# Gated WKV cross-attention followed by a gated GELU feed-forward layer

A Trainium2 kernel in raw Bass, and a series of changes to it. Each change is traced through the code, then its result is given.

For each of four batches the kernel normalises `x`, runs a WKV recurrence over 16 units of 128 channels by 512 tokens, adds the gated result to `xT`, normalises again and applies two matrix products with a GELU between them. A batch has 128 slots: slots 0 to 63 hold the 64 groups of the first product, slots 64 to 127 the quarters of the 16 groups of the second, and the front work of later units is woven into these slots. Weights are split into a high and a low fp16 part in the first batch, stored to `parts_dram` in 16 steps of four pieces, and reloaded into the two halves of `W`. Every engine walks the same slot list, and counting semaphores such as `mm_done`, `w_stored`, `w_landed`, `x2_done` and `saved` order the engines and the transfers.

## The inputs

The reference program's inputs, by name, type and shape:

~~~text
x: float32 [4, 1024, 1024]
ctx_2048: float32 [4, 1024, 1024]
g_xattn: float32 [1]
g_ffn: float32 [1]
L0_xattn_w: float32 [1024]
L0_xattn_u: float32 [1024]
L0_ffn_W0: float32 [4096, 1024]
L0_ffn_bias0: float32 [4096]
L0_ffn_W1: float32 [1024, 4096]
L0_ffn_bias1: float32 [1024]
~~~

## The kernel

This version passes the check below.

~~~python
from contextlib import ExitStack
import numpy as np
import concourse.bass as bass
from concourse import mybir
ALU = mybir.AluOpType
ACT = mybir.ActivationFunctionType
F32 = mybir.dt.float32
F16 = mybir.dt.float16
P = 128
B, L, H, N = 4, 1024, 1024, 4096
CB = H // P
TILES = L // P
HALF = 512
HT = HALF // P
UNITS = 2 * CB
NB = N // P
Q = 4
STEPS = NB // Q
GROUPS1 = 2 * NB
GROUPS = GROUPS1 + 2 * CB
SLOTS = 4 * NB
BANKS = 3
RING1, RING2 = 5, 3
EPS = 1e-5
W_SCALE = 1024.0
U_MAX = 88.0
SEED = 1e-30
UNIT_SLOT = {}
LN1_SLOT = {}
LN2_SLOT = {}
def place_front():
    for i, k in enumerate((5, 6, 9, 12, 14, 17, 20, 22)):
        UNIT_SLOT[CB + i] = k
    for i, k in enumerate((37, 38, 41, 44, 46, 49, 52, 54, 64, 65, 68, 71, 73, 76, 79, 81)):
        UNIT_SLOT[UNITS + i] = k
    for i in range(HT):
        LN1_SLOT[HT + i] = 1 + i
        LN1_SLOT[2 * HT + i] = 33 + i
        LN1_SLOT[3 * HT + i] = 60 + i
        LN2_SLOT[HT + i] = (27 + i, 29 + i)
    for i in range(TILES):
        LN2_SLOT[TILES + i] = (88 + 2 * i, 90 + 2 * i)
    for i in range(HT):
        LN1_SLOT[2 * TILES + i] = 107 + i
    for b in (1, 2):
        at, n, T = SLOTS * b, UNITS * (b + 1), TILES * (b + 1)
        for i, k in enumerate((1, 4, 8, 12, 16, 20, 24, 28, 37, 40, 44, 48, 52, 56, 60, 64)):
            UNIT_SLOT[n + i] = at + k
        for i in range(HT):
            LN1_SLOT[T + HT + i] = at + 33 + i
            if b + 2 < B:
                LN1_SLOT[T + TILES + i] = at + 119 + i
        for i in range(TILES):
            LN2_SLOT[T + i] = (at + 72 + 6 * i, at + 75 + 6 * i)
place_front()
UNITS_AT = {k: [n for n in UNIT_SLOT if UNIT_SLOT[n] == k] for k in set(UNIT_SLOT.values())}
LN1_AT = {k: T for T, k in LN1_SLOT.items()}
X2T_AT = {k[0]: T for T, k in LN2_SLOT.items()}
X2_AT = {k[1]: T for T, k in LN2_SLOT.items()}
def group_of(b, k):
    if k < GROUPS1:
        return GROUPS * b + k
    return GROUPS * b + GROUPS1 + (k - GROUPS1) // Q if k % Q == Q - 1 else None
def ring_slot(g):
    if g < NB:
        return g % RING1, g // RING1
    slot = (g - NB) % RING2
    return slot, (g - NB) // RING2 + len(range(slot, NB, RING1))
def build(nc, x, xT, vT, g_xattn, g_ffn, w, u, wrow, w0, bias0, w1, bias1, out):
    x2_dram = nc.dram_tensor("x2_dram", (B, CB, P, 2, HALF), F32).ap()
    x2_view = x2_dram.rearrange("b (h c) p u t -> b c u p h t", h=2)
    parts_dram = nc.dram_tensor("parts_dram", (2 * STEPS, P, 2 * Q * 1024), F16).ap()
    with ExitStack() as ctx:
        def sb(name, shape, dt=F32):
            return ctx.enter_context(nc.sbuf_tensor(name, shape, dt))
        def ps(name, shape, dt=F32):
            return ctx.enter_context(nc.psum_tensor(name, shape, dt))
        def sem(name):
            return ctx.enter_context(nc.semaphore(name))
        def sems(name, n=2):
            return [sem(f"{name}{i}") for i in range(n)]
        ident, ident16 = sb("ident", [P, P]), sb("ident16", [P, P], F16)
        gates, tg = sb("gates", [P, 2]), sb("tg", [P, 2])
        power, negt = sb("power", [P, 1]), sb("negt", [P, TILES])
        w_u, wn, decay = sb("w_u", [P, 2, CB]), sb("wn", [P, CB]), sb("decay", [P, CB])
        wp, uu, bonus, shift = sb("wp", [P, CB]), sb("uu", [P, CB]), sb("bonus", [P, CB]), sb("shift", [P, CB])
        grow = sb("grow", [P, H])
        b0, b1 = sb("b0", [P, NB]), sb("b1", [P, CB])
        xin = sb("xin", [P, HT, H])
        stats, mv, rstd = sb("stats", [P, 2, 2, 6]), sb("mv", [P, 2, 2, 2]), sb("rstd", [P, 2, 2, 2])
        xh = sb("xh", [P, H], F16)
        V = sb("V", [P, 2, HALF])
        S = sb("S", [P, 2, 2, HALF + 1])
        state = sb("state", [P, UNITS, 2])
        X2 = sb("X2", [P, UNITS, HALF])
        XT = sb("XT", [P, CB, L], F16)
        DT = sb("DT", [P, NB, L], F16)
        stage = sb("stage", [P, RING2, 1024])
        W = sb("W", [P, 2, 2, Q, 1024], F16)
        e16 = sb("e16", [P, 2, HALF], F16)
        xo = sb("xo", [P, 2, L])
        ring = [stage[:, i, :] for i in range(RING2)] + [xo[:, i, :] for i in range(2)]
        acc = [ps(f"acc{i}", [P, HALF]) for i in range(BANKS)]
        front = [ps(f"front{i}", [P, 2, HALF]) for i in range(2)]
        back = ps("back", [P, CB, P], F16)
        s_const, s_pool0, s_dve0, s_act0 = (sem(f"s_{n}") for n in ("const", "pool0", "dve0", "act0"))
        x_landed, v_landed, xT_landed = sems("x_landed", HT), sems("v_landed"), sems("xT_landed", 4)
        x2_stored, xo_landed, out_stored = sems("x2_stored"), sems("xo_landed"), sems("out_stored")
        wst_landed, w_landed, w_stored = sems("wst_landed", RING1), sems("w_landed"), sems("w_stored")
        bn_done, mv_done, ve_done, rstd_done = (sems(n) for n in ("bn_done", "mv_done", "ve_done", "rstd_done"))
        xn_done, xn_ready, xh_ready = sem("xn_done"), sem("xn_ready"), sem("xh_ready")
        kt_done, e_ready, y_done, x2_done = (sem(n) for n in ("kt_done", "e_ready", "y_done", "x2_done"))
        seeded, ev_done, q_done, p_done, den_done, num_done, rec_done, begun, saved = (
            sem(n) for n in ("seeded", "ev_done", "q_done", "p_done", "den_done", "num_done", "rec_done", "begun",
                             "saved"))
        x2t_done, xt_done, xt_copied = sem("x2t_done"), sem("xt_done"), sem("xt_copied")
        hi_done, ws_done, lo_done = sem("hi_done"), sem("ws_done"), sem("lo_done")
        mm_done, acc_drained, out_added = sem("mm_done"), sem("acc_drained"), sem("out_added")
        block = ctx.enter_context(nc.Block())
        def unit_banks(n):
            if n < CB and n % 3 == 2:
                return acc[0][:, :], acc[1][:, :]
            pair = front[n % 3 if n < CB else n % 2]
            return pair[:, 0, :], pair[:, 1, :]
        def last_stage_of(b):
            return GROUPS * (b + 1)
        def parts_to_w(engine, s):
            engine.dma_start(W[:, s % 2, :, :, :].rearrange("p a q n -> p (a q n)"), parts_dram[s])\
                .then_inc(w_landed[s % 2], 16)
        @block.sync
        def _(sp):
            def load_x(T):
                half, slot = T // HT, T % HT
                if half:
                    sp.wait_ge(kt_done, CB * half)
                sp.dma_start(xin[:, slot, :], x[T]).then_inc(x_landed[slot], 16)
            def load_v(n):
                if n >= 2:
                    sp.wait_ge(ev_done, n - 1)
                sp.dma_start(V[:, n % 2, :], vT[n // UNITS, n % UNITS]).then_inc(v_landed[n % 2], 16)
            def load_xT(n):
                b, i = divmod(n, UNITS)
                if n >= 4:
                    sp.wait_ge(x2_done, n - 3)
                if b:
                    sp.wait_ge(x2t_done, TILES * (b - 1) + HT * (i // CB + 1))
                    sp.wait_ge(x2_stored[(b - 1) % 2], 16 * CB * ((b - 1) // 2 + 1))
                sp.dma_start(X2[:, i, :], xT[b, i]).then_inc(xT_landed[n % 4], 16)
            def store_x2(n):
                b, i = divmod(n, UNITS)
                sp.wait_ge(x2_done, n + 1)
                sp.dma_start(x2_dram[b, i // 2], X2[:, i - 1:i + 1, :]).then_inc(x2_stored[b % 2], 16)
            def load_piece(g):
                slot, n = ring_slot(g)
                if n:
                    sp.wait_ge(lo_done, NB if g < NB + RING2 and g >= NB else g - (RING1 if g < NB else RING2) + 1)
                src = w0[g] if g < NB else w1[g - NB]
                sp.dma_start(ring[slot], src).then_inc(wst_landed[slot], 16)
            def store_piece(g):
                s = g // Q
                sp.wait_ge(lo_done, g + 1)
                sp.dma_start(parts_dram[s].rearrange("p (a q n) -> p a q n", a=2, q=Q)[:, :, g % Q, :],
                             W[:, s % 2, :, g % Q, :]).then_inc(w_stored[s % 2], 16)
            def load_parts(s, groups):
                sp.wait_ge(mm_done, groups)
                parts_to_w(sp, s)
            def load_xo(b, s):
                if b or s >= 2:
                    sp.wait_ge(out_stored[s % 2], 16 * (HT * b + s // 2))
                sp.wait_ge(x2_stored[b % 2], 16 * CB * (b // 2 + 1))
                if b == 0 and s < 2:
                    sp.wait_ge(lo_done, NB)
                sp.dma_start(xo[:, s % 2, :].rearrange("p (h t) -> p h t", h=2), x2_view[b, s // 2, s % 2])\
                    .then_inc(xo_landed[s % 2], 16)
            def store_out(b, s):
                sp.wait_ge(out_added, 2 * CB * b + 2 * (s + 1))
                sp.dma_start(out[b, s], xo[:, s % 2, :]).then_inc(out_stored[s % 2], 16)
            for T in range(HT):
                load_x(T)
            load_v(0)
            load_v(1)
            for n in range(4):
                load_xT(n)
            for g in range(RING1):
                load_piece(g)
            for n in range(CB):
                load_v(n + 2)
                if n < 4:
                    for g in (2 * n, 2 * n + 1):
                        store_piece(g)
                        load_piece(g + RING1)
                load_xT(n + 4)
                if n % 2:
                    store_x2(n)
                if n == 5:
                    for T in range(HT, 2 * HT):
                        load_x(T)
            for b in range(B):
                for k in range(SLOTS):
                    K = SLOTS * b + k
                    if b == 0:
                        if 1 <= k <= NB - 2 * Q:
                            store_piece(k - 1 + 2 * Q)
                            if k - 1 + 2 * Q + RING1 < NB:
                                load_piece(k - 1 + 2 * Q + RING1)
                        if k == NB - Q:
                            sp.wait_ge(w_stored[0], 16 * NB // 2)
                            load_parts(0, NB - Q)
                            sp.wait_ge(w_stored[1], 16 * NB // 2)
                        if k == NB + 2 * Q:
                            for g in range(NB, NB + RING2):
                                load_piece(g)
                        g = None
                        if GROUPS1 - Q < k <= GROUPS1:
                            g = NB + k - GROUPS1 + Q - 1
                        elif GROUPS1 < k <= SLOTS - 2 * Q and (k - GROUPS1 - 1) % (2 * Q) < Q:
                            g = NB + Q * ((k - GROUPS1 - 1) // (2 * Q) + 1) + (k - GROUPS1 - 1) % (2 * Q)
                        if g is not None:
                            if g + RING2 < 2 * NB:
                                load_piece(g + RING2)
                            store_piece(g)
                        if k == SLOTS - 2 * Q:
                            sp.wait_ge(w_stored[0], 16 * NB)
                            sp.wait_ge(w_stored[1], 16 * NB)
                            load_parts(0, group_of(0, k - 1) + 1)
                    for n in UNITS_AT.get(K, ()):
                        if n + 2 < UNITS * B:
                            load_v(n + 2)
                        if n % UNITS < UNITS - 4:
                            load_xT(n + 4)
                        if n % 2 == 0 and n % UNITS and n > CB:
                            store_x2(n - 1)
                        if n % CB == CB - 1 and (n + 1) // CB < 2 * B:
                            for T in range((n + 1) // CB * HT, ((n + 1) // CB + 1) * HT):
                                load_x(T)
                    for n in UNITS_AT.get(K - 4, ()):
                        if n % UNITS == UNITS - 1:
                            store_x2(n)
                    for n in UNITS_AT.get(K + 3, ()):
                        if n % UNITS == 0:
                            for i in range(4):
                                load_xT(n + i)
                    if k >= GROUPS1 - 2 and (k + 2) % (2 * Q) == 0 and k + 2 < SLOTS:
                        load_xo(b, (k + 2 - GROUPS1) // (2 * Q))
                    if k >= GROUPS1 + 2 * Q and k % (2 * Q) == 2:
                        store_out(b, (k - GROUPS1) // (2 * Q) - 1)
                    if b and k == 2:
                        store_out(b - 1, STEPS - 1)
            store_out(B - 1, STEPS - 1)
            for slot in range(2):
                sp.wait_ge(out_stored[slot], 16 * HT * B)
        @block.gpsimd
        def _(pool):
            nc.gpsimd.memset(ident[:, :], 0.0).then_inc(s_pool0, 1)
            nc.gpsimd.memset(power[:, :], -0.5).then_inc(s_pool0, 1)
            nc.gpsimd.iota(negt[:, :], [[-P, TILES]], base=0, channel_multiplier=-1,
                           allow_small_or_imprecise_dtypes=True).then_inc(s_pool0, 1)
            nc.gpsimd.memset(state[:, 0:CB, :], SEED).then_inc(s_pool0, 1)
            pool.wait_ge(s_pool0, 4)
            nc.gpsimd.affine_select(out=ident[:, :], in_=ident[:, :], compare_op=ALU.not_equal, fill=1.0,
                                    base=0, pattern=[[-1, P]], channel_multiplier=1).then_inc(s_pool0, 1)
            pool.wait_ge(s_pool0, 5)
            nc.gpsimd.tensor_copy(ident16[:, :], ident[:, :]).then_inc(s_pool0, 1)
            def rstd_of(i, T):
                pool.wait_ge(ve_done[i], T + 1)
                nc.gpsimd.tensor_tensor(rstd[:, i, T % 2, 1:2], rstd[:, i, T % 2, 0:1], power[:, :], ALU.pow)\
                    .then_inc(rstd_done[i], 1)
            def residual(n):
                pool.wait_ge(y_done, n + 1)
                pool.wait_ge(xT_landed[n % 4], 16 * (n // 4 + 1))
                slot = X2[:, n % UNITS, :]
                nc.gpsimd.tensor_tensor(slot, slot, S[:, n % 2, 1, 0:HALF], ALU.add).then_inc(x2_done, 1)
            def lo_piece(g):
                pool.wait_ge(ws_done, g + 1)
                nc.gpsimd.tensor_tensor(W[:, (g // Q) % 2, 1, g % Q, :], ring[ring_slot(g)[0]],
                                        W[:, (g // Q) % 2, 0, g % Q, :], ALU.subtract).then_inc(lo_done, 1)
            for T in range(HT):
                rstd_of(0, T)
            for n in range(CB):
                if n < 4:
                    lo_piece(2 * n)
                residual(n)
                if n < 4:
                    lo_piece(2 * n + 1)
            for T in range(HT):
                rstd_of(1, T)
            for b in range(B):
                for k in range(SLOTS):
                    K = SLOTS * b + k
                    if K + 1 in LN1_AT:
                        rstd_of(0, LN1_AT[K + 1])
                    if K in X2T_AT:
                        rstd_of(1, X2T_AT[K])
                    for n in UNITS_AT.get(K - 3, ()):
                        residual(n)
                    if b == 0 and 1 <= k <= NB - 2 * Q:
                        lo_piece(k - 1 + 2 * Q)
                    if b == 0 and GROUPS1 - Q <= k < GROUPS1:
                        lo_piece(NB + k - GROUPS1 + Q)
                    if b == 0 and GROUPS1 <= k < SLOTS - 2 * Q and k % (2 * Q) < Q:
                        lo_piece(NB + Q * ((k - GROUPS1) // (2 * Q) + 1) + k % Q)
        @block.scalar
        def _(act):
            for to, src in ((grow[:, :], wrow), (w_u[:, 0, :], w), (w_u[:, 1, :], u), (gates[:, 0:1], g_xattn),
                            (gates[:, 1:2], g_ffn), (b0[:, :], bias0), (b1[:, :], bias1)):
                act.dma_start(to, src).then_inc(s_const, 16)
            act.wait_ge(s_const, 16 * 7)
            act.wait_ge(s_dve0, 3)
            nc.scalar.activation(tg[:, :], gates[:, :], ACT.Tanh).then_inc(s_act0, 1)
            nc.scalar.activation(decay[:, :], wn[:, :], ACT.Exp).then_inc(s_act0, 1)
            act.wait_ge(s_dve0, 5)
            nc.scalar.activation(bonus[:, :], uu[:, :], ACT.Exp).then_inc(s_act0, 1)
            def exps(n):
                act.wait_ge(kt_done, n + 1)
                if n == 0:
                    act.wait_ge(s_dve0, 6)
                bank = unit_banks(n)[0]
                nc.scalar.activation(bank, bank, ACT.Exp, bias=shift[:, n % CB:n % CB + 1]).then_inc(e_ready, 1)
            def copy_xt(T):
                act.wait_ge(xt_done, T + 1)
                tile = T % TILES
                nc.scalar.activation(XT[:, :, P * tile:P * (tile + 1)], back[:, :, :], ACT.Copy)\
                    .then_inc(xt_copied, 1)
            def load_parts(s, groups):
                act.wait_ge(mm_done, groups)
                parts_to_w(act, s)
            def hi_piece(g):
                s = g // Q
                slot, n = ring_slot(g)
                act.wait_ge(wst_landed[slot], 16 * (n + 1))
                if 2 <= s < STEPS:
                    act.wait_ge(mm_done, g - 2 * Q + 1)
                elif s >= STEPS:
                    v = s - STEPS
                    act.wait_ge(mm_done, GROUPS1 - Q * (2 - v) + Q if v < 2 else GROUPS1 + 2 * (v - 1))
                if g % Q == 0 and s >= 2:
                    act.wait_ge(w_stored[s % 2], 16 * Q * (s // 2))
                nc.scalar.activation(W[:, s % 2, 0, g % Q, :], ring[slot], ACT.Copy, scale=W_SCALE)\
                    .then_inc(hi_done, 1)
                act.wait_ge(hi_done, g + 1)
                nc.scalar.activation(ring[slot], ring[slot], ACT.Copy, scale=W_SCALE).then_inc(ws_done, 1)
            def gelu(b, k):
                m = GROUPS * b + k
                half, nb = divmod(k, NB) if b == 0 else (k % 2, k // 2)
                act.wait_ge(mm_done, m + 1)
                nc.scalar.activation(DT[:, nb, HALF * half:HALF * (half + 1)], acc[m % BANKS][:, :], ACT.Gelu,
                                     bias=b0[:, nb:nb + 1], scale=1.0 / W_SCALE).then_inc(acc_drained, 1)
            def round_e(b, g):
                m = GROUPS * b + GROUPS1 + g
                act.wait_ge(mm_done, m + 1)
                if b or g >= 2:
                    act.wait_ge(out_added, 2 * CB * b + g - 1)
                nc.scalar.activation(e16[:, g % 2, :], acc[m % BANKS][:, :], ACT.Identity,
                                     bias=b1[:, g // 2:g // 2 + 1], scale=1.0 / W_SCALE).then_inc(acc_drained, 1)
            for n in range(CB):
                exps(n)
                if n < 4:
                    hi_piece(2 * n)
                    hi_piece(2 * n + 1)
            for T in range(HT):
                copy_xt(T)
            for b in range(B):
                for k in range(SLOTS):
                    K = SLOTS * b + k
                    if (b, k) in ((0, NB), (1, 0)):
                        for slot in range(2):
                            act.wait_ge(w_stored[slot], 16 * NB // 2 if b == 0 else 16 * NB)
                    if b == 0 and NB <= k < 2 * NB - Q and k % Q == 0:
                        load_parts((k - NB) // Q + 1, k)
                    if b and k % (2 * Q) == 0 and not (b == B - 1 and k == SLOTS - 2 * Q):
                        load_parts((k // (2 * Q) + 1) % (2 * STEPS),
                                   GROUPS * b if k == 0 else group_of(b, k - 1) + 1)
                    for n in UNITS_AT.get(K, ()):
                        exps(n)
                    if K in X2_AT:
                        copy_xt(X2_AT[K])
                    if k < GROUPS1:
                        gelu(b, k)
                    elif k % Q == Q - 1:
                        round_e(b, (k - GROUPS1) // Q)
                    if b == 0 and k < NB - 2 * Q:
                        hi_piece(k + 2 * Q)
                    if b == 0 and GROUPS1 - Q - 1 <= k < GROUPS1 - 1:
                        hi_piece(NB + k - GROUPS1 + Q + 1)
                    if b == 0 and GROUPS1 - 1 <= k < SLOTS - 2 * Q - 1 and (k + 1) % (2 * Q) < Q:
                        hi_piece(NB + Q * ((k + 1 - GROUPS1) // (2 * Q) + 1) + (k + 1) % Q)
        @block.vector
        def _(dve):
            def stats_of(i, T, halves, free):
                if T >= 2:
                    dve.wait_ge(free, T - 1)
                if T >= 1:
                    dve.wait_ge(mv_done[i], T)
                for h in range(2):
                    nc.vector.bn_stats(stats[:, i, h, :], halves[h]).then_inc(bn_done[i], 1)
                dve.wait_ge(bn_done[i], 2 * T + 2)
                nc.vector.bn_aggr(mv[:, i, T % 2, :], stats[:, i, :, :].rearrange("p h k -> p (h k)"))\
                    .then_inc(mv_done[i], 1)
                dve.wait_ge(mv_done[i], T + 1)
                nc.vector.tensor_scalar(rstd[:, i, T % 2, 0:1], mv[:, i, T % 2, 1:2], EPS, None, ALU.add)\
                    .then_inc(ve_done[i], 1)
            def stats_x(T):
                dve.wait_ge(x_landed[T % HT], 16 * (T // HT + 1))
                stats_of(0, T, [xin[:, T % HT, 0:HALF], xin[:, T % HT, HALF:H]], xn_done)
            def norm_x(T):
                row = xin[:, T % HT, :]
                dve.wait_ge(rstd_done[0], T + 1)
                nc.vector.tensor_scalar(row, row, mv[:, 0, T % 2, 0:1], rstd[:, 0, T % 2, 1:2],
                                        ALU.subtract, ALU.mult).then_inc(xn_done, 1)
                dve.wait_ge(xn_done, T + 1)
                if T == 0:
                    dve.wait_ge(s_dve0, 2)
                    dve.wait_ge(s_pool0, 6)
                nc.vector.scalar_tensor_tensor(row, grow[:, :], negt[:, T % TILES:T % TILES + 1], row,
                                               ALU.mult, ALU.add).then_inc(xn_ready, 1)
            def post(T):
                dve.wait_ge(x2t_done, T + 1)
                rows = front[T % 2]
                stats_of(1, T, [rows[:, 0, :], rows[:, 1, :]], xh_ready)
                dve.wait_ge(rstd_done[1], T + 1)
                if T:
                    dve.wait_ge(xt_done, T)
                nc.vector.tensor_scalar(xh[:, :], rows[:, :, :].rearrange("p h c -> p (h c)"),
                                        mv[:, 1, T % 2, 0:1], rstd[:, 1, T % 2, 1:2],
                                        ALU.subtract, ALU.mult).then_inc(xh_ready, 1)
            def unit(n):
                b, i, j, c = n // UNITS, n % UNITS, n % 2, n % CB
                E, EV = unit_banks(n)
                S_p, S_q = S[:, j, 0, :], S[:, j, 1, :]
                if n >= 2:
                    dve.wait_ge(x2_done, n - 1)
                dve.wait_ge(v_landed[j], 16 * (n // 2 + 1))
                if i < CB:
                    nc.vector.tensor_scalar(state[:, i, 0:1], V[:, j, 0:1], SEED, None, ALU.mult)\
                        .then_inc(begun, 1)
                    dve.wait_ge(begun, CB * b + i + 1)
                else:
                    dve.wait_ge(saved, CB * b + c + 1)
                nc.vector.tensor_copy(S[:, j, :, 0], state[:, i, :]).then_inc(seeded, 1)
                dve.wait_ge(e_ready, n + 1)
                nc.vector.tensor_tensor(EV, E, V[:, j, :], ALU.mult).then_inc(ev_done, 1)
                dve.wait_ge(seeded, n + 1)
                nc.vector.tensor_tensor_scan(S_q[:, 1:], decay[:, c:c + 1].to_broadcast([P, HALF]), E,
                                             S_q[:, 0:1], ALU.mult, ALU.add).then_inc(q_done, 1)
                dve.wait_ge(ev_done, n + 1)
                nc.vector.tensor_tensor_scan(S_p[:, 1:], decay[:, c:c + 1].to_broadcast([P, HALF]), EV,
                                             S_p[:, 0:1], ALU.mult, ALU.add).then_inc(p_done, 1)
                dve.wait_ge(q_done, n + 1)
                nc.vector.scalar_tensor_tensor(E, E, bonus[:, c:c + 1], S_q[:, 0:HALF], ALU.mult, ALU.add)\
                    .then_inc(den_done, 1)
                dve.wait_ge(p_done, n + 1)
                nc.vector.scalar_tensor_tensor(EV, EV, bonus[:, c:c + 1], S_p[:, 0:HALF], ALU.mult, ALU.add)\
                    .then_inc(num_done, 1)
                if i < CB:
                    nc.vector.tensor_copy(state[:, i + CB, :], S[:, j, :, HALF]).then_inc(saved, 1)
                dve.wait_ge(den_done, n + 1)
                nc.vector.reciprocal(S_q[:, 0:HALF], E).then_inc(rec_done, 1)
                dve.wait_ge(num_done, n + 1)
                dve.wait_ge(rec_done, n + 1)
                nc.vector.scalar_tensor_tensor(S_q[:, 0:HALF], EV, tg[:, 0:1], S_q[:, 0:HALF],
                                               ALU.mult, ALU.mult).then_inc(y_done, 1)
            def add_out(b, g):
                s, half = divmod(g, 2)
                dve.wait_ge(acc_drained, GROUPS * b + GROUPS1 + g + 1)
                dve.wait_ge(xo_landed[s % 2], 16 * (HT * b + s // 2 + 1))
                o = xo[:, s % 2, HALF * half:HALF * (half + 1)]
                nc.vector.scalar_tensor_tensor(o, e16[:, half, :], tg[:, 1:2], o, ALU.mult, ALU.add)\
                    .then_inc(out_added, 1)
            dve.wait_ge(s_const, 16 * 7)
            nc.vector.tensor_scalar(wp[:, :], w_u[:, 0, :], 0.0, None, ALU.max).then_inc(s_dve0, 1)
            nc.vector.tensor_scalar(grow[:, :], grow[:, :], 0.0, None, ALU.max).then_inc(s_dve0, 1)
            nc.vector.tensor_scalar(wn[:, :], w_u[:, 0, :], 0.0, None, ALU.min).then_inc(s_dve0, 1)
            dve.wait_ge(s_dve0, 3)
            nc.vector.tensor_tensor(uu[:, :], w_u[:, 1, :], wp[:, :], ALU.add).then_inc(s_dve0, 1)
            dve.wait_ge(s_dve0, 4)
            nc.vector.tensor_scalar(uu[:, :], uu[:, :], U_MAX, None, ALU.min).then_inc(s_dve0, 1)
            dve.wait_ge(s_dve0, 5)
            nc.vector.tensor_scalar(shift[:, :], uu[:, :], 0.0, -0.5, ALU.max, ALU.mult).then_inc(s_dve0, 1)
            dve.wait_ge(s_pool0, 6)
            stats_x(0)
            for T in range(HT):
                if T + 1 < HT:
                    stats_x(T + 1)
                norm_x(T)
            dve.wait_ge(s_act0, 3)
            for n in range(CB):
                unit(n)
            for T in range(HT):
                post(T)
            for b in range(B):
                for k in range(SLOTS):
                    K = SLOTS * b + k
                    if K + 1 in LN1_AT:
                        stats_x(LN1_AT[K + 1])
                    if K in LN1_AT:
                        norm_x(LN1_AT[K])
                    for n in UNITS_AT.get(K, ()):
                        unit(n)
                    if K in X2T_AT:
                        post(X2T_AT[K])
                    if k > GROUPS1 and k % Q == 1 and k >= GROUPS1 + Q:
                        add_out(b, (k - GROUPS1) // Q - 1)
                    if b and k == 1:
                        add_out(b - 1, 2 * CB - 1)
            add_out(B - 1, 2 * CB - 1)
        @block.tensor
        def _(pe):
            def transpose_piece(n, j):
                c = n % CB
                bank = unit_banks(n)[0]
                return nc.tensor.transpose(bank[:, P * j:P * (j + 1)], xin[:, j, P * c:P * (c + 1)], ident[:, :])
            def unit(n):
                b, i = divmod(n, UNITS)
                if i % CB == 0:
                    pe.wait_ge(xn_ready, TILES * b + HT * (i // CB) + HT)
                    if n:
                        pe.wait_ge(xh_ready, TILES * b if b else HT)
                pe.wait_ge(y_done, n - 1 if n >= CB else n - 2)
                for j in range(HT):
                    mm = transpose_piece(n, j)
                mm.then_inc(kt_done, 1)
            def tokens_x2(T):
                b, tile = divmod(T, TILES)
                h = tile // HT
                pe.wait_ge(x2_done, UNITS * b + CB * (h + 1))
                pe.wait_ge(y_done, UNITS * b + (UNITS if b else CB * (h + 1)))
                if T >= 2:
                    pe.wait_ge(xh_ready, T - 1)
                for c in range(CB):
                    mm = nc.tensor.transpose(front[T % 2][:, c // HT, P * (c % HT):P * (c % HT + 1)],
                                             X2[:, CB * h + c, P * (tile % HT):P * (tile % HT + 1)], ident[:, :])
                mm.then_inc(x2t_done, 1)
            def channels_x2(T):
                pe.wait_ge(xh_ready, T + 1)
                if T:
                    pe.wait_ge(xt_copied, T)
                for c in range(CB):
                    mm = nc.tensor.transpose(back[:, c, :], xh[:, P * c:P * (c + 1)], ident16[:, :])
                mm.then_inc(xt_done, 1)
            def group1(b, k):
                m = GROUPS * b + k
                if b == 0:
                    half, nb = divmod(k, NB)
                    if half == 0:
                        pe.wait_ge(lo_done, nb + 1)
                    elif nb % Q == 0:
                        pe.wait_ge(w_landed[(nb // Q) % 2], 16 * (nb // Q // 2 + 1))
                else:
                    nb, half = divmod(k, 2)
                    if k % (2 * Q) == 0:
                        pe.wait_ge(w_landed[(nb // Q) % 2], 16 * (Q + CB * (b - 1) + nb // Q // 2 + 1))
                if m >= BANKS:
                    pe.wait_ge(acc_drained, m - BANKS + 1)
                for c in range(CB):
                    for part in range(2):
                        mm = nc.tensor.matmul(acc[m % BANKS][:, :], W[:, (nb // Q) % 2, part, nb % Q, P * c:P * (c + 1)],
                                              XT[:, c, HALF * half:HALF * (half + 1)],
                                              start=(c == 0 and part == 0), stop=(c == CB - 1 and part == 1))
                mm.then_inc(mm_done, 1)
            def quarter2(b, k):
                g, q = divmod(k - GROUPS1, Q)
                s, half = divmod(g, 2)
                m = GROUPS * b + GROUPS1 + g
                if b == 0 and half == 0:
                    pe.wait_ge(lo_done, NB + Q * s + q + 1)
                if b and half == 0 and q == 0:
                    pe.wait_ge(w_landed[s % 2], 16 * (Q + CB * (b - 1) + Q + s // 2 + 1))
                if q == 0:
                    pe.wait_ge(acc_drained, m - BANKS + 1)
                if g == 0 and q == Q - 1:
                    pe.wait_ge(acc_drained, GROUPS * b + GROUPS1)
                for c in range(CB):
                    nb = CB * q + c
                    for part in range(2):
                        mm = nc.tensor.matmul(acc[m % BANKS][:, :], W[:, s % 2, part, q, P * c:P * (c + 1)],
                                              DT[:, nb, HALF * half:HALF * (half + 1)],
                                              start=(nb == 0 and part == 0), stop=(nb == NB - 1 and part == 1))
                if q == Q - 1:
                    mm.then_inc(mm_done, 1)
            pe.wait_ge(s_pool0, 6)
            for j in range(HT):
                pe.wait_ge(xn_ready, j + 1)
                for n in range(3):
                    mm = transpose_piece(n, j)
                    if j == HT - 1:
                        mm.then_inc(kt_done, 1)
            for n in range(3, CB):
                unit(n)
            for T in range(HT):
                tokens_x2(T)
                if T:
                    channels_x2(T - 1)
            channels_x2(HT - 1)
            for b in range(B):
                for k in range(SLOTS):
                    K = SLOTS * b + k
                    for n in UNITS_AT.get(K, ()):
                        unit(n)
                    if K in X2_AT:
                        channels_x2(X2_AT[K])
                    if K in X2T_AT:
                        tokens_x2(X2T_AT[K])
                    if k == 0:
                        pe.wait_ge(xt_copied, TILES * (b + 1) if b else HT)
                    if b == 0 and k == NB:
                        pe.wait_ge(xt_copied, TILES)
                    if k < GROUPS1:
                        group1(b, k)
                    else:
                        quarter2(b, k)
def kernel(x, ctx_2048, g_xattn, g_ffn, L0_xattn_w, L0_xattn_u, L0_ffn_W0, L0_ffn_bias0, L0_ffn_W1,
           L0_ffn_bias1):
    import concourse.bacc as bacc
    from concourse.bass_utils import run_bass_kernel_spmd
    def blocks(v, n):
        return np.asarray(v).reshape(n, P).T
    def units(v):
        return np.asarray(v).reshape(B, 2, HALF, CB, P).transpose(0, 1, 3, 4, 2).reshape(B, UNITS, P, HALF)
    arrays = {
        "x": np.asarray(x).reshape(B * TILES, P, H),
        "xT": units(x),
        "vT": units(ctx_2048),
        "g_xattn": np.broadcast_to(np.asarray(g_xattn).reshape(1, 1), (P, 1)),
        "g_ffn": np.broadcast_to(np.asarray(g_ffn).reshape(1, 1), (P, 1)),
        "w": blocks(L0_xattn_w, CB),
        "u": blocks(L0_xattn_u, CB),
        "wrow": np.broadcast_to(np.asarray(L0_xattn_w).reshape(1, H), (P, H)),
        "w0": np.asarray(L0_ffn_W0).reshape(NB, P, CB, P).transpose(0, 3, 2, 1).reshape(NB, P, 1024),
        "bias0": blocks(L0_ffn_bias0, NB),
        "w1": np.asarray(L0_ffn_W1).reshape(CB, P, Q, CB, P).transpose(0, 2, 4, 3, 1).reshape(NB, P, 1024),
        "bias1": blocks(L0_ffn_bias1, CB),
    }
    arrays = {n: np.ascontiguousarray(a) for n, a in arrays.items()}
    nc = bacc.Bacc("TRN2", target_bir_lowering=False, num_devices=1)
    args = {n: nc.dram_tensor(f"{n}_in", a.shape, mybir.dt.from_np(a.dtype), kind="ExternalInput").ap()
            for n, a in arrays.items()}
    out = nc.dram_tensor("out", (B, CB, P, L), F32, kind="ExternalOutput").ap()
    build(nc, **args, out=out)
    r = run_bass_kernel_spmd(nc, [{f"{n}_in": a for n, a in arrays.items()}], core_ids=[0])
    return r.results[0]["out"].reshape(B, H, L).transpose(0, 2, 1)
~~~

## The check

Each version is built for the chip and then run in the instruction-level simulator with its race detector on. The run must end, and the outputs must be finite and agree with the reference within bounds. A version can fail by a data race (a PSUM bank conflict among them), a semaphore race, a deadlock, NaN or inf, wrong values, a read of memory that it has not written, or a refusal by the build. The simulator fills memory that was never written with NaN and refuses most reads of bytes that still belong to an earlier tile.

## Change 1, to the kernel above

~~~diff
--- before.py
+++ after.py
@@ -124,9 +124,6 @@
             return pair[:, 0, :], pair[:, 1, :]
         def last_stage_of(b):
             return GROUPS * (b + 1)
-        def parts_to_w(engine, s):
-            engine.dma_start(W[:, s % 2, :, :, :].rearrange("p a q n -> p (a q n)"), parts_dram[s])\
-                .then_inc(w_landed[s % 2], 16)
         @block.sync
         def _(sp):
             def load_x(T):
@@ -163,7 +160,8 @@
                              W[:, s % 2, :, g % Q, :]).then_inc(w_stored[s % 2], 16)
             def load_parts(s, groups):
                 sp.wait_ge(mm_done, groups)
-                parts_to_w(sp, s)
+                sp.dma_start(W[:, s % 2, :, :, :].rearrange("p a q n -> p (a q n)"), parts_dram[s])\
+                    .then_inc(w_landed[s % 2], 16)
             def load_xo(b, s):
                 if b or s >= 2:
                     sp.wait_ge(out_stored[s % 2], 16 * (HT * b + s // 2))
@@ -207,6 +205,8 @@
                             sp.wait_ge(w_stored[0], 16 * NB // 2)
                             load_parts(0, NB - Q)
                             sp.wait_ge(w_stored[1], 16 * NB // 2)
+                        if NB <= k < 2 * NB - Q and k % Q == 0:
+                            load_parts((k - NB) // Q + 1, k)
                         if k == NB + 2 * Q:
                             for g in range(NB, NB + RING2):
                                 load_piece(g)
@@ -223,6 +223,9 @@
                             sp.wait_ge(w_stored[0], 16 * NB)
                             sp.wait_ge(w_stored[1], 16 * NB)
                             load_parts(0, group_of(0, k - 1) + 1)
+                    elif k % (2 * Q) == 0 and not (b == B - 1 and k == SLOTS - 2 * Q):
+                        load_parts((k // (2 * Q) + 1) % (2 * STEPS),
+                                   GROUPS * b if k == 0 else group_of(b, k - 1) + 1)
                     for n in UNITS_AT.get(K, ()):
                         if n + 2 < UNITS * B:
                             load_v(n + 2)
@@ -321,9 +324,6 @@
                 tile = T % TILES
                 nc.scalar.activation(XT[:, :, P * tile:P * (tile + 1)], back[:, :, :], ACT.Copy)\
                     .then_inc(xt_copied, 1)
-            def load_parts(s, groups):
-                act.wait_ge(mm_done, groups)
-                parts_to_w(act, s)
             def hi_piece(g):
                 s = g // Q
                 slot, n = ring_slot(g)
@@ -362,14 +362,6 @@
             for b in range(B):
                 for k in range(SLOTS):
                     K = SLOTS * b + k
-                    if (b, k) in ((0, NB), (1, 0)):
-                        for slot in range(2):
-                            act.wait_ge(w_stored[slot], 16 * NB // 2 if b == 0 else 16 * NB)
-                    if b == 0 and NB <= k < 2 * NB - Q and k % Q == 0:
-                        load_parts((k - NB) // Q + 1, k)
-                    if b and k % (2 * Q) == 0 and not (b == B - 1 and k == SLOTS - 2 * Q):
-                        load_parts((k // (2 * Q) + 1) % (2 * STEPS),
-                                   GROUPS * b if k == 0 else group_of(b, k - 1) + 1)
                     for n in UNITS_AT.get(K, ()):
                         exps(n)
                     if K in X2_AT:
~~~

The change moves every reload of `W` from `parts_dram` off the scalar queue onto the sync queue, and removes `parts_to_w` and the scalar waits on `w_stored` at `(0, NB)` and `(1, 0)`. Two things are to be checked: whether every sync read of `parts_dram` follows a `w_stored` wait covering the pieces it reads, and whether no `mm_done` wait in sync's `load_parts` holds back a transfer that those matmul groups need.

For the first product's weights `store_piece` raises `w_stored[0]` for the 16 pieces of steps 0, 2, 4, 6 and `w_stored[1]` for the 16 of steps 1, 3, 5, 7, so each reaches 256. Sync waits for 256 on both at slot 28, ahead of the loads of steps 1 to 7 at slots 32, 36, ..., 56. At slot 120 it waits for 512 on both, 32 pieces each, ahead of every load of batches 1 to 3. Each read is covered on the queue that issues it.

The load of step s at slot k waits `mm_done` >= k, groups 0 to k - 1. At slot 32 these use the converted pieces; later they use reloads up to step s - 2, issued at slot k - 8 or before, and their end frees half `s % 2`. In later batches the groups before slot k use steps up to k/8 - 1, also issued already.

Units in earlier slots take `load_v` issued two units ahead, and `load_x` and `load_xT` issued before them, and `load_xo` runs two slots before its step. Each reload stands four or eight slots before its first reader, and sync's other waits look at most three slots ahead, so they do not hold it back. No `mm_done` wait needs a later sync line.

Verdict: it passes the check.

Result: the version passed the check.

## Change 2, on top of change 1

~~~diff
--- before.py
+++ after.py
@@ -229,9 +229,9 @@
                     for n in UNITS_AT.get(K, ()):
                         if n + 2 < UNITS * B:
                             load_v(n + 2)
-                        if n % UNITS < UNITS - 4:
+                        if n + 4 < UNITS * B:
                             load_xT(n + 4)
-                        if n % 2 == 0 and n % UNITS and n > CB:
+                        if n % 2 == 0:
                             store_x2(n - 1)
                         if n % CB == CB - 1 and (n + 1) // CB < 2 * B:
                             for T in range((n + 1) // CB * HT, ((n + 1) // CB + 1) * HT):
@@ -424,10 +424,10 @@
                 dve.wait_ge(v_landed[j], 16 * (n // 2 + 1))
                 if i < CB:
                     nc.vector.tensor_scalar(state[:, i, 0:1], V[:, j, 0:1], SEED, None, ALU.mult)\
-                        .then_inc(begun, 1)
-                    dve.wait_ge(begun, CB * b + i + 1)
+                        .then_inc(saved, 1)
+                    dve.wait_ge(saved, n + 1)
                 else:
-                    dve.wait_ge(saved, CB * b + c + 1)
+                    dve.wait_ge(saved, n - CB + 1 + CB)
                 nc.vector.tensor_copy(S[:, j, :, 0], state[:, i, :]).then_inc(seeded, 1)
                 dve.wait_ge(e_ready, n + 1)
                 nc.vector.tensor_tensor(EV, E, V[:, j, :], ALU.mult).then_inc(ev_done, 1)
~~~

The change lets `load_xT(n + 4)` run across batch boundaries, calls `store_x2(n - 1)` at every even unit, and counts the state seeding on `saved` instead of `begun`. Two things are to be checked: whether each `x2_stored` wait in `load_xT` depends only on stores the sync queue has already issued, and whether each `saved` wait proves the `state` write that the next `tensor_copy` reads.

With the new bound, unit 12 at slot 14 calls `load_xT(16)`, which waits `x2_stored[0]` >= 16 * 8 = 128. By then sync has issued `store_x2` for units 1, 3, 5, 7 in the front loop, for 7 again at unit 8 and for 9 at unit 10: 6 * 16 = 96. `store_x2(11)` stands after `load_xT(n + 4)` in the same slot, so sync would wait on itself. This fault lies at slot 14, after the front loop of eight units.

In that front loop unit 0 raises `saved` twice: to 1 by its seeding `tensor_scalar`, and to 2 by the copy into `state[:, i + CB, :]`. Unit 1's seeding would make it 3, yet `dve.wait_ge(saved, n + 1)` asks for 2, which unit 0 alone supplies.

The following `tensor_copy` reads `state[:, 1, :]` with no wait on the write just before it. The Trainium skill's page "VectorE: DVE Perf Modes" says that a same-engine read after a write is not safe without a semaphore. The read of `state` races with its write in unit 1, before slot 14 is reached.

Verdict: it fails with a data race.

Result: the version failed with a data race.

~~~text
RaceCondition: Single-core race (core 0)
READ(state) without proper synchronization with prior op WRITE(state) which is DVE instruction #41, but this READ is only synchronized with DVE instructions through #39.
Prior Instruction I-2889 : DVE TensorScalarPtr wait:S[v_landed1]>=16 out=[dt.float32@state_set+2:[[32, 128], [1, 1]]] in=[dt.float32@V_set+512:[[1024, 128], [1, 1]], 0.000000000000000000000000000001] op0=AluOpType.mult reverse0=False op1=AluOpType.bypass reverse1=False apply_transpose=False is_tensor_scalar_addr=False is_scalar_tensor_tensor=False is_tensor_tensor_scan=False negate_second_output=False  update:S[saved]++1
Current Instruction I-2891 : DVE TensorCopy wait:S[saved]>=2 out=[dt.float32@S_set+1026:[[2052, 128], [513, 2]]] in=[dt.float32@state_set+2:[[32, 128], [1, 2]]]  update:S[seeded]++1
~~~

## Change 3, to the kernel above

~~~diff
--- before.py
+++ after.py
@@ -163,7 +163,8 @@
                              W[:, s % 2, :, g % Q, :]).then_inc(w_stored[s % 2], 16)
             def load_parts(s, groups):
                 sp.wait_ge(mm_done, groups)
-                parts_to_w(sp, s)
+                sp.dma_start(W[:, s % 2, :, :, :].rearrange("p a q n -> p (a q n)"), parts_dram[s])\
+                    .then_inc(w_landed[s % 2], 16)
             def load_xo(b, s):
                 if b or s >= 2:
                     sp.wait_ge(out_stored[s % 2], 16 * (HT * b + s // 2))
@@ -207,6 +208,8 @@
                             sp.wait_ge(w_stored[0], 16 * NB // 2)
                             load_parts(0, NB - Q)
                             sp.wait_ge(w_stored[1], 16 * NB // 2)
+                        if NB <= k < 2 * NB - Q and k % Q == 0:
+                            load_parts((k - NB) // Q + 1, k)
                         if k == NB + 2 * Q:
                             for g in range(NB, NB + RING2):
                                 load_piece(g)
@@ -362,9 +365,6 @@
             for b in range(B):
                 for k in range(SLOTS):
                     K = SLOTS * b + k
-                    if (b, k) in ((0, NB), (1, 0)):
-                        for slot in range(2):
-                            act.wait_ge(w_stored[slot], 16 * NB // 2 if b == 0 else 16 * NB)
                     if b == 0 and NB <= k < 2 * NB - Q and k % Q == 0:
                         load_parts((k - NB) // Q + 1, k)
                     if b and k % (2 * Q) == 0 and not (b == B - 1 and k == SLOTS - 2 * Q):
~~~

The change writes out the DMA in sync's `load_parts`, adds sync loads for steps 1 to 7 beside the scalar ones, and removes the scalar waits on `w_stored` at `(0, NB)` and `(1, 0)`. Two things are to be checked: whether every scalar read of `parts_dram` is ordered after the `store_piece` transfers it reads, and whether each `w_landed` wait proves that all writes to that half of `W` have landed.

Scalar's load at slot 32 reads step 1 of `parts_dram`. `hi_piece(12)` has waited `w_stored[1]` >= 64, the four pieces of step 1, so this source is written. The destination is half 1 of `W`, which last held step 7: `store_piece(28)` to `store_piece(31)` read it and take `w_stored[1]` from 192 to 256. Scalar's last wait on that count before slot 32 is `16 * Q * (s // 2)` in `hi_piece(28)`, with s = 7: 192.

The load itself waits only `mm_done` >= 32. Group 31 asked for `lo_done` 32, which follows the subtraction and not the stores. No line orders the store of piece 28 before scalar's overwrite, so read and write of half 1 race, and step 7 in `parts_dram` can receive bytes of step 1.

Sync's own load of step 1 writes half 1 too, so `w_landed[1]` >= 16 at nb 4 does not prove that both writes landed. That second fault comes later: this load stands behind sync's wait for 256 at slot 28, while piece 28's store is issued at sync slot 21.

Verdict: it fails with a data race.

Result: the version failed with a data race.

~~~text
RaceCondition: Single-core race (core 0)
WRITE(W) without proper synchronization with prior op READ(W) that updates w_stored1 to 208, but this WRITE only waited on w_stored1 >= 192. Both are SDMA packets (numbered per (queue, engine) ring, over the whole run, in the order their producers registered them): prior is packets on HWDGE queue of SP (qSPDynamicHW) engines 0,1,2,3,4,5,6,7,8,9,10,11,12,13,14,15 (#108 on engine 0); current is packets on HWDGE queue of Activation (qActDynamicHW) engines 0,1,2,3,4,5,6,7,8,9,10,11,12,13,14,15 (#7 on engine 0): different DMA queues, and nothing but a waited semaphore orders packets across queues.  [cut]
[cut]
~~~

## Change 4, on top of change 1

~~~diff
--- before.py
+++ after.py
@@ -110,9 +110,8 @@
         bn_done, mv_done, ve_done, rstd_done = (sems(n) for n in ("bn_done", "mv_done", "ve_done", "rstd_done"))
         xn_done, xn_ready, xh_ready = sem("xn_done"), sem("xn_ready"), sem("xh_ready")
         kt_done, e_ready, y_done, x2_done = (sem(n) for n in ("kt_done", "e_ready", "y_done", "x2_done"))
-        seeded, ev_done, q_done, p_done, den_done, num_done, rec_done, begun, saved = (
-            sem(n) for n in ("seeded", "ev_done", "q_done", "p_done", "den_done", "num_done", "rec_done", "begun",
-                             "saved"))
+        seeded, ev_done, q_done, p_done, den_done, num_done, rec_done, saved = (
+            sem(n) for n in ("seeded", "ev_done", "q_done", "p_done", "den_done", "num_done", "rec_done", "saved"))
         x2t_done, xt_done, xt_copied = sem("x2t_done"), sem("xt_done"), sem("xt_copied")
         hi_done, ws_done, lo_done = sem("hi_done"), sem("ws_done"), sem("lo_done")
         mm_done, acc_drained, out_added = sem("mm_done"), sem("acc_drained"), sem("out_added")
@@ -210,12 +209,8 @@
                         if k == NB + 2 * Q:
                             for g in range(NB, NB + RING2):
                                 load_piece(g)
-                        g = None
-                        if GROUPS1 - Q < k <= GROUPS1:
-                            g = NB + k - GROUPS1 + Q - 1
-                        elif GROUPS1 < k <= SLOTS - 2 * Q and (k - GROUPS1 - 1) % (2 * Q) < Q:
-                            g = NB + Q * ((k - GROUPS1 - 1) // (2 * Q) + 1) + (k - GROUPS1 - 1) % (2 * Q)
-                        if g is not None:
+                        if GROUPS1 <= k < GROUPS1 + NB:
+                            g = k - GROUPS1 + NB
                             if g + RING2 < 2 * NB:
                                 load_piece(g + RING2)
                             store_piece(g)
@@ -229,9 +224,9 @@
                     for n in UNITS_AT.get(K, ()):
                         if n + 2 < UNITS * B:
                             load_v(n + 2)
-                        if n % UNITS < UNITS - 4:
+                        if n + 4 < UNITS * B:
                             load_xT(n + 4)
-                        if n % 2 == 0 and n % UNITS and n > CB:
+                        if n % 2 == 0:
                             store_x2(n - 1)
                         if n % CB == CB - 1 and (n + 1) // CB < 2 * B:
                             for T in range((n + 1) // CB * HT, ((n + 1) // CB + 1) * HT):
@@ -239,10 +234,6 @@
                     for n in UNITS_AT.get(K - 4, ()):
                         if n % UNITS == UNITS - 1:
                             store_x2(n)
-                    for n in UNITS_AT.get(K + 3, ()):
-                        if n % UNITS == 0:
-                            for i in range(4):
-                                load_xT(n + i)
                     if k >= GROUPS1 - 2 and (k + 2) % (2 * Q) == 0 and k + 2 < SLOTS:
                         load_xo(b, (k + 2 - GROUPS1) // (2 * Q))
                     if k >= GROUPS1 + 2 * Q and k % (2 * Q) == 2:
@@ -424,10 +415,10 @@
                 dve.wait_ge(v_landed[j], 16 * (n // 2 + 1))
                 if i < CB:
                     nc.vector.tensor_scalar(state[:, i, 0:1], V[:, j, 0:1], SEED, None, ALU.mult)\
-                        .then_inc(begun, 1)
-                    dve.wait_ge(begun, CB * b + i + 1)
+                        .then_inc(saved, 1)
+                    dve.wait_ge(saved, n + 1)
                 else:
-                    dve.wait_ge(saved, CB * b + c + 1)
+                    dve.wait_ge(saved, n - CB + 1 + CB)
                 nc.vector.tensor_copy(S[:, j, :, 0], state[:, i, :]).then_inc(seeded, 1)
                 dve.wait_ge(e_ready, n + 1)
                 nc.vector.tensor_tensor(EV, E, V[:, j, :], ALU.mult).then_inc(ev_done, 1)
~~~

The change replaces `begun` by `saved`, handles one second-layer weight piece per slot on the sync queue, drops the separate batch-start `load_xT` calls for an unbroken `n + 4` prefetch, and stores `X2` at every even unit. Two things are to be checked: whether each `saved` wait proves the `state` write read next, and whether `load_xT` waits only for events reachable without later sync instructions.

For a unit with `i < CB` two instructions now raise `saved`: the seeding `tensor_scalar` and the later copy into `state[:, i + CB, :]`. After unit 0 the count is 2. Unit 1 writes `state[:, 1, 0:1]`, which would make it 3, and then executes `dve.wait_ge(saved, n + 1)` with n + 1 = 2, a value that unit 0 alone supplies.

The next `tensor_copy` reads `state[:, 1, :]` into `S`. Both instructions sit on VectorE, and the Trainium skill's page "VectorE: DVE Perf Modes" says the drain between them does not make such a read safe. The read of `state` is unordered against its write: a data race in unit 1 of the front loop.

Unit 12 at slot 14 calls `load_xT(16)`, which waits `x2_stored[0]` >= 128. Sync has issued stores for units 1, 3, 5, 7, then 7 again and 9, so 6 * 16 = 96, and `store_x2(11)` follows that wait in the same queue. This second fault would stop sync, but only after the front loop, where the race has already occurred.

Verdict: it fails with a data race.

Result: the version failed with a data race.

~~~text
RaceCondition: Single-core race (core 0)
READ(state) without proper synchronization with prior op WRITE(state) which is DVE instruction #41, but this READ is only synchronized with DVE instructions through #39.
Prior Instruction I-2841 : DVE TensorScalarPtr wait:S[v_landed1]>=16 out=[dt.float32@state_set+2:[[32, 128], [1, 1]]] in=[dt.float32@V_set+512:[[1024, 128], [1, 1]], 0.000000000000000000000000000001] op0=AluOpType.mult reverse0=False op1=AluOpType.bypass reverse1=False apply_transpose=False is_tensor_scalar_addr=False is_scalar_tensor_tensor=False is_tensor_tensor_scan=False negate_second_output=False  update:S[saved]++1
Current Instruction I-2843 : DVE TensorCopy wait:S[saved]>=2 out=[dt.float32@S_set+1026:[[2052, 128], [513, 2]]] in=[dt.float32@state_set+2:[[32, 128], [1, 2]]]  update:S[seeded]++1
~~~
